# A change to a kernel

A Trainium2 kernel in raw Bass. Each change is traced through the code before it is run; then its result is given, and at the end why.

## The inputs

The reference program's inputs, by name, type and shape:

~~~text
L0_attn_x: float32 [2, 1024, 512]
L0_attn_w_qkv: float32 [3072, 512]
L0_attn_w_o: float32 [512, 2048]
L0_attn_qn_g: float32 [128]
L0_attn_qn_b: float32 [128]
L0_attn_kn_g: float32 [128]
L0_attn_kn_b: float32 [128]
L0_ffn_wq_gate: int32 [1408, 512]
L0_ffn_s_gate: float32 [1408]
L0_ffn_wq_up: int32 [1408, 512]
L0_ffn_s_up: float32 [1408]
L0_ffn_wq_down: int32 [512, 1408]
L0_ffn_s_down: float32 [512]
~~~

## The kernel

This version passes the check below. Parts that the changes do not touch are left out, as marked.

~~~python
from contextlib import ExitStack
import concourse.bass as bass
from concourse import mybir
F32 = mybir.dt.float32
F32R = mybir.dt.float32r
BF16 = mybir.dt.bfloat16
I32 = mybir.dt.int32
ALU = mybir.AluOpType
ACT = mybir.ActivationFunctionType
AX_X = mybir.AxisListType.X
P = 128
B, S, DIM = 2, 1024, 512
H, HKV, D = 16, 4, 128
REP = H // HKV
HID = 1408
EPS = 1e-5
ZERO_POINT = 128.0
KC = DIM // P
NC = HID // P
TILES = B * S // P
TG = 4
TPG = TILES // TG
GTOK = TPG * P
QKV_TILES = (H + 2 * HKV)
NST = S // P
KV_COLS = (REP + 2) * D
QK_COLS = (REP + 1) * D
def ffn_events():
    first = [[] for _ in range(NC)]
    for c in range(NC - 1):
        first[c] = [("g", c + 1), ("u", c + 1), ("d", c + 1)]
    for t in range(TPG):
        first[2 + 2 * t].append(("x", t))
    for r in range(3):
        first[3 + 2 * r].append(("q", r))
    middle = [[] for _ in range(NC)]
    items = [("q", r) for r in range(7)] + [("o", h) for h in range(5)]
    for n, item in enumerate(items):
        middle[n * NC // len(items)].append(item)
    for t in range(TPG):
        middle[1 + 2 * t].append(("x", t))
    last = [[] for _ in range(NC)]
    items = [("q", r) for r in range(7)] + [("o", h) for h in range(6)]
    for n, item in enumerate(items):
        last[n * NC // len(items)].append(item)
    return first, middle, last
def ffn_block(nc, dram, scratch):
    x, wqkv, wo, wg, wu, wd, sg, su, sd = (
        dram[k] for k in ("x", "wqkv", "wo", "wg", "wu", "wd", "sg", "su", "sd"))
    xT_out, wqkvT_out, woT_out, gate_out = scratch
    FIRST, MIDDLE, LAST = ffn_events()
    prologue = [("x", t) for t in range(TPG)] + [("g", 0), ("u", 0), ("d", 0)]
    def slots(tg):
        return FIRST if isinstance(tg, int) and tg == 0 else LAST if isinstance(tg, int) and tg == TG - 1 else MIDDLE
    def flat(by_slot):
        return [e for slot in by_slot for e in slot]
    lists = {"pro": prologue, "first": flat(FIRST), "middle": flat(MIDDLE), "last": flat(LAST)}
    def count(events, kinds):
        return sum(e[0] in kinds for e in events)
    def before(tg, kinds):
        if isinstance(tg, int) and tg == 0:
            return count(prologue, kinds)
        return count(prologue, kinds) + count(lists["first"], kinds) + (tg - 1) * count(lists["middle"], kinds)
    RAW = "gudqo"
    STAGED = "qo"
    PRE = "gudx"
    RAW_RING, STAGE_RING, X_RING, H_RING, GU_RING = 2, 2, 2, 2, 3
    ctx = ExitStack()
    with ctx:
        def sb(name, shape, dt=F32):
            return ctx.enter_context(nc.sbuf_tensor(name, shape, dt))
        def sem(name):
            return ctx.enter_context(nc.semaphore(name))
# ... lines 74 to 76 left out
        xT = sb("xT", [P, 2, TPG, 2, KC, P], F32R)
        hT = sb("hT", [P, H_RING, 2, GTOK], F32R)
        raw = sb("raw", [P, RAW_RING, DIM])
        stage = sb("stage", [P, STAGE_RING, 2, KC, P], F32R)
        xin = sb("xin", [P, X_RING, DIM])
        hf = sb("hf", [P, H_RING, GTOK])
        gbuf = sb("gbuf", [P, 2, DIM])
        sd_row = sb("sd_row", [P, DIM])
        s_col = sb("s_col", [P, 2, NC])
        ident = sb("ident", [P, P])
        stats = sb("stats", [P, X_RING, 6])
        moments = sb("moments", [P, X_RING, 2])
        veps = sb("veps", [P, X_RING, 1])
# ... lines 90 to 93 left out
        prep = ctx.enter_context(nc.psum_tensor("prep", [P, DIM], F32))
        gu = ctx.enter_context(nc.psum_tensor("gu", [P, GU_RING, GTOK], F32))
        y = ctx.enter_context(nc.psum_tensor("y", [P, TPG, DIM], F32))
        ident_zero = sem("ident_zero")
        ident_ready = sem("ident_ready")
        scales_in = sem("scales_in")
# ... lines 100 to 107 left out
        hi_done = sem("hi_done")
        lo_done = sem("lo_done")
# ... lines 110 to 114 left out
        h_done = sem("h_done")
        hhi_done = sem("hhi_done")
        hlo_done = sem("hlo_done")
        down_done = sem("down_done")
        yscaled = sem("yscaled")
        g_done = sem("g_done")
        g_out = [sem(f"g_out{i}") for i in range(2)]
        def walk(tg):
            seen = []
            for c, events in enumerate(slots(tg)):
                for n, e in enumerate(events):
                    yield c, n, e, list(seen)
                    seen.append(e)
        def prologue_walk():
            for n, e in enumerate(prologue):
                yield 0, n, e, prologue[:n]
        def index(tg, seen, kinds="gudqox"):
            if tg is None:
                return count(seen, kinds)
            return before(tg, kinds) + count(seen, kinds)
        def ring(tg, seen, kinds, n):
            return count(seen, kinds) % n
        def uses(events, kinds, n, slot):
            return len(range(slot, count(events, kinds), n))
        def ring_uses(tg, seen, kinds, n, slot):
# ... lines 140 to 163 left out
        def all_walks(engine, body):
            body(None)
            body(0)
            with engine.Fori(1, TG - 1) as tg:
                body(tg)
            body(TG - 1)
        block = ctx.enter_context(nc.Block())
        @block.gpsimd
        def _(pool):
            pool.memset(minus_half[:, :], -0.5).then_inc(ident_zero, 1)
            pool.memset(eps_col[:, :], EPS).then_inc(ident_zero, 1)
            pool.memset(ident[:, :], 0.0).then_inc(ident_zero, 1)
            pool.wait_ge(ident_zero, 3)
            pool.affine_select(out=ident[:, :], in_=ident[:, :], compare_op=ALU.not_equal, fill=1.0,
                               base=0, pattern=[[-1, P]], channel_multiplier=1).then_inc(ident_ready, 1)
            def rstd_of(n, slot):
                pool.wait_ge(moments_done, n + 1)
                pool.tensor_tensor(veps[:, slot, :], moments[:, slot, 1:2], eps_col[:, :], ALU.add).then_inc(veps_done, 1)
                pool.wait_ge(veps_done, n + 1)
                pool.tensor_tensor(rstd[:, slot, :], veps[:, slot, :], minus_half[:, :], ALU.pow).then_inc(rstd_done, 1)
            def low_of_h(n, s):
                pool.wait_ge(hhi_done, n + 1)
                pool.tensor_tensor(hT[:, s, 1, :], hf[:, s, :], hT[:, s, 0, :], ALU.subtract).then_inc(hlo_done, 1)
            def body(tg):
                events = prologue_walk() if tg is None else walk(tg)
                todo = {}
                for c, n, e, seen in events:
                    todo.setdefault(c, []).append((e, seen))
                for c in range(1 if tg is None else NC):
                    for e, seen in todo.get(c, []):
                        if e[0] == "x":
                            rstd_of(index(tg, seen, "x"), ring(tg, seen, "x", X_RING))
                    if tg is not None:
                        low_of_h(tg * NC + c, c % H_RING)
            all_walks(pool, body)
        @block.sync
        def _(sp):
            sp.dma_start(sd_row[:, :], sd.rearrange("(a n) -> a n", a=1).to_broadcast([P, DIM])).then_inc(scales_in, 16)
            with nc.allow_non_contiguous_dma(reason="two columns of scales, once"):
                sp.dma_start(s_col[:, 0, :], sg.rearrange("(c p) -> p c", p=P)).then_inc(scales_in, 16)
                sp.dma_start(s_col[:, 1, :], su.rearrange("(c p) -> p c", p=P)).then_inc(scales_in, 16)
            def load(tg, e, seen):
                kind, n = e
                prev = previous(tg, seen, "x" if kind == "x" else RAW, X_RING if kind == "x" else RAW_RING)
                if prev is not None:
                    sp.wait_ge(turned, prev)
                if kind == "x":
                    slot = ring(tg, seen, "x", X_RING)
                    tile = n if tg is None else (tg + 1) * TPG + n
                    sp.dma_start(xin[:, slot, :], x[tile]).then_inc(x_in[slot], 16)
                    return
                slot = ring(tg, seen, RAW, RAW_RING)
                done = 0 if tg is None or (isinstance(tg, int) and tg == 0) else before(tg, kind) if kind in "qo" else 0
                src = {"g": lambda: wg[n], "u": lambda: wu[n], "d": lambda: wd[n],
                       "q": lambda: wqkv[done + n], "o": lambda: wo[done + n]}[kind]()
                dst = raw[:, slot, :]
                if kind in "gud":
                    dst = dst.bitcast(I32)
                if kind in "do":
                    dst = dst.rearrange("p (r j) -> p r j", r=KC)
                sp.dma_start(dst, src).then_inc(raw_in[slot], 16)
            def store(tg, e, seen):
                kind, n = e
                if kind in STAGED:
                    slot = ring(tg, seen, STAGED, STAGE_RING)
                    done = 0 if isinstance(tg, int) and tg == 0 else before(tg, kind)
                    out = (wqkvT_out if kind == "q" else woT_out)[done + n]
                    sp.wait_ge(lo_done, index(tg, seen) + 1)
                    sp.dma_start(out, stage[:, slot].bitcast(F32)).then_inc(stage_out[slot], 16)
                if kind == "x" and n == TPG - 1:
                    group = 0 if tg is None else tg + 1
                    sp.wait_ge(lo_done, index(tg, seen) + 1)
                    sp.dma_start(xT_out[group], xT[:, group % 2].bitcast(F32)).then_inc(xT_stored, 16)
            def store_gate(tg, t):
                sp.wait_ge(g_done, tg * TPG + t + 1)
                sp.dma_start(gate_out[tg * TPG + t], gbuf[:, t % 2, :]).then_inc(g_out[t % 2], 16)
            def body(tg):
                events = [(c, e, seen) for c, _, e, seen in (prologue_walk() if tg is None else walk(tg))]
                for k in range(min(2, len(events))):
                    load(tg, *events[k][1:])
                at = 0
                for c in range(1 if tg is None else NC):
                    while at < len(events) and events[at][0] == c:
                        store(tg, *events[at][1:])
                        if at + 2 < len(events):
                            load(tg, *events[at + 2][1:])
                        at += 1
                    if c == 0 and tg is not None and not (isinstance(tg, int) and tg == 0):
                        for t in range(TPG):
                            store_gate(tg - 1, t)
            all_walks(sp, body)
            for t in range(TPG):
                store_gate(TG - 1, t)
            staged = lists["first"] + lists["middle"] * 2 + lists["last"]
            for slot in range(STAGE_RING):
                n = sum(uses(ev, STAGED, STAGE_RING, slot) * k
                        for ev, k in ((lists["first"], 1), (lists["middle"], TG - 2), (lists["last"], 1)))
                sp.wait_ge(stage_out[slot], 16 * n)
            sp.wait_ge(xT_stored, 16 * TG)
            for i in range(2):
                sp.wait_ge(g_out[i], 16 * TILES // 2)
        def destination(tg, e, seen, part):
            kind, n = e
            if kind == "x":
                parity = 0 if tg is None else (tg + 1) % 2
                return xT[:, parity, n, part]
            if kind in "gu":
                return (wgT if kind == "g" else wuT)[:, part, :, n * P:(n + 1) * P]
            if kind == "d":
                return wdT[:, part, n, :].rearrange("p (c n) -> p c n", c=KC)
            return stage[:, ring(tg, seen, STAGED, STAGE_RING), part]
        bank = prep[:, :].rearrange("p (c n) -> p c n", c=KC)
        @block.scalar
        def _(act):
            act.wait_ge(scales_in, 48)
            def high(tg, e, seen):
                i = index(tg, seen)
                kind, n = e
                if kind in STAGED:
                    slot = ring(tg, seen, STAGED, STAGE_RING)
                    used = ring_uses(tg, seen, STAGED, STAGE_RING, slot)
                    if not isinstance(used, int) or used > 0:
                        act.wait_ge(stage_out[slot], 16 * used)
                if kind == "x" and n == 0 and tg is not None:
                    if isinstance(tg, int) and tg == 0:
                        pass
                    else:
                        act.wait_ge(gate_done, tg * NC)
                        act.wait_ge(up_done, tg * NC)
                        act.wait_ge(xT_stored, 16 * tg)
                act.wait_ge(turned, i + 1)
                act.copy(destination(tg, e, seen, 0), bank).then_inc(hi_done, 1)
            def silu(tg, c):
                n = tg * NC + c
                act.wait_ge(gate_done, n + 1)
                if c >= H_RING:
                    act.wait_ge(hlo_done, n - H_RING + 1)
                elif not (isinstance(tg, int) and tg == 0):
                    act.wait_ge(hlo_done, tg * NC)
                act.activation(hf[:, c % H_RING, :], gu[:, (2 * c) % GU_RING, :], ACT.Silu,
                               scale=s_col[:, 0, c:c + 1]).then_inc(silu_done, 1)
            def high_of_h(tg, c):
                n = tg * NC + c
                act.wait_ge(h_done, n + 1)
                if c >= H_RING:
                    act.wait_ge(down_done, n - H_RING + 1)
                elif not (isinstance(tg, int) and tg == 0):
                    act.wait_ge(down_done, tg * NC - (1 - c) if c else tg * NC)
                act.copy(hT[:, c % H_RING, 0, :], hf[:, c % H_RING, :]).then_inc(hhi_done, 1)
            def gates(tg):
                for t in range(TPG):
                    act.wait_ge(yscaled, tg * TPG + t + 1)
                    act.activation(gbuf[:, t % 2, :], gbuf[:, t % 2, :], ACT.Silu).then_inc(g_done, 1)
            def body(tg):
                todo = {}
                for c, n, e, seen in (prologue_walk() if tg is None else walk(tg)):
                    todo.setdefault(c, []).append((e, seen))
                if tg is None:
                    for e, seen in todo[0]:
                        high(tg, e, seen)
                    return
                for c in range(NC):
                    events = todo.get(c, [])
                    for k, step in enumerate((lambda: silu(tg, c), lambda: high_of_h(tg, c), lambda: None, lambda: None)):
                        if k < len(events):
                            high(tg, *events[k])
                        step()
                    if c == 0 and not (isinstance(tg, int) and tg == 0):
                        gates(tg - 1)
            all_walks(act, body)
            gates(TG - 1)
        @block.vector
        def _(dve):
            def ready(tg, e, seen):
# ... lines 338 to 344 left out
                if kind == "x":
                    slot = ring(tg, seen, "x", X_RING)
                    k = index(tg, seen, "x")
                    dve.wait_ge(x_in[slot], 16 * (ring_uses(tg, seen, "x", X_RING, slot) + 1))
                    dve.bn_stats(stats[:, slot, :], xin[:, slot, :]).then_inc(stats_done, 1)
                    dve.wait_ge(stats_done, k + 1)
                    dve.tensor_copy(touched[:, :], stats[:, slot, 0:1])
                    dve.bn_aggr(moments[:, slot, :], stats[:, slot, :]).then_inc(moments_done, 1)
                    dve.wait_ge(rstd_done, k + 1)
                    dve.tensor_scalar(xin[:, slot, :], xin[:, slot, :], moments[:, slot, 0:1], rstd[:, slot, :],
                                      ALU.subtract, ALU.mult).then_inc(pre_done, 1)
            def low(tg, e, seen):
                dve.wait_ge(hi_done, index(tg, seen) + 1)
                dve.tensor_tensor(destination(tg, e, seen, 1), bank, destination(tg, e, seen, 0),
                                  ALU.subtract).then_inc(lo_done, 1)
            def gated(tg, c):
                n = tg * NC + c
                dve.wait_ge(up_done, n + 1)
                dve.wait_ge(silu_done, n + 1)
                dve.scalar_tensor_tensor(hf[:, c % H_RING, :], gu[:, (2 * c + 1) % GU_RING, :], s_col[:, 1, c:c + 1],
                                         hf[:, c % H_RING, :], ALU.mult, ALU.mult).then_inc(h_done, 1)
            def scale_y(tg):
                dve.wait_ge(down_done, (tg + 1) * NC)
                for t in range(TPG):
                    if t >= 2 or not (isinstance(tg, int) and tg == 0):
                        dve.wait_ge(g_out[t % 2], 16 * (tg * (TPG // 2) + t // 2))
                    dve.tensor_tensor(gbuf[:, t % 2, :], y[:, t, :], sd_row[:, :], ALU.mult).then_inc(yscaled, 1)
            def body(tg):
                todo = {}
                events = [(c, e, seen) for c, _, e, seen in (prologue_walk() if tg is None else walk(tg))]
                for c, e, seen in events:
                    todo.setdefault(c, []).append((e, seen))
                following = [(e, seen) for _, e, seen in events][1:]
                if tg is None:
                    ready(tg, *todo[0][0])
                    for e, seen in todo[0]:
                        if following:
                            ready(tg, *following.pop(0))
                        low(tg, e, seen)
                    return
                ready(tg, *events[0][1:])
                for c in range(NC):
                    slot_events = todo.get(c, [])
                    for k in range(4):
                        if k < len(slot_events):
                            if following:
                                ready(tg, *following.pop(0))
                            low(tg, *slot_events[k])
                        if k == 1:
                            gated(tg, c)
                    if c == 0 and not (isinstance(tg, int) and tg == 0):
                        scale_y(tg - 1)
            dve.wait_ge(scales_in, 48)
            all_walks(dve, body)
            scale_y(TG - 1)
        @block.tensor
        def _(pe):
            pe.wait_ge(ident_ready, 1)
            def turn(tg, e, seen):
                kind, n = e
                if kind in PRE:
                    pe.wait_ge(pre_done, index(tg, seen, PRE) + 1)
                else:
                    slot = ring(tg, seen, RAW, RAW_RING)
                    pe.wait_ge(raw_in[slot], 16 * (ring_uses(tg, seen, RAW, RAW_RING, slot) + 1))
                i = index(tg, seen)
                if not (isinstance(i, int) and i == 0):
                    pe.wait_ge(lo_done, i)
                src = xin[:, ring(tg, seen, "x", X_RING), :] if kind == "x" else raw[:, ring(tg, seen, RAW, RAW_RING), :]
                for k in range(KC):
                    last = pe.transpose(prep[:, k * P:(k + 1) * P], src[:, k * P:(k + 1) * P], ident[:, :])
                last.then_inc(turned, 1)
            def hidden(tg, c, side):
                w = (wgT, wuT)[side]
                use = 2 * c + side
                if use >= GU_RING:
                    n = tg * NC + (use - GU_RING) // 2
                    pe.wait_ge(silu_done if (use - GU_RING) % 2 == 0 else h_done, n + 1)
                elif not (isinstance(tg, int) and tg == 0):
                    pe.wait_ge(silu_done, tg * NC)
                    pe.wait_ge(h_done, tg * NC)
                out = gu[:, use % GU_RING, :].rearrange("p (t n) -> p t n", t=TPG)
                parity = tg % 2
                for k in range(KC):
                    for wp, xp in ((0, 0), (0, 1), (1, 0)):
                        last = pe.matmul(out, w[:, wp, k, c * P:(c + 1) * P], xT[:, parity, :, xp, k, :],
                                         start=(k == 0 and wp == xp == 0), stop=(k == KC - 1 and wp == 1))
                last.then_inc(up_done if side else gate_done, 1)
            def down(tg, c):
                pe.wait_ge(hlo_done, tg * NC + c + 1)
                if c == 0 and not (isinstance(tg, int) and tg == 0):
                    pe.wait_ge(yscaled, tg * TPG)
                for t in range(TPG):
                    for hp, wp in ((0, 0), (0, 1), (1, 0)):
                        last = pe.matmul(y[:, t, :], hT[:, c % H_RING, hp, t * P:(t + 1) * P], wdT[:, wp, c, :],
                                         start=(c == 0 and hp == wp == 0), stop=(c == NC - 1 and hp == 1))
                last.then_inc(down_done, 1)
            def body(tg):
                todo = {}
                for c, n, e, seen in (prologue_walk() if tg is None else walk(tg)):
                    todo.setdefault(c, []).append((e, seen))
                if tg is None:
                    for e, seen in todo[0]:
                        turn(tg, e, seen)
                    pe.wait_ge(lo_done, len(prologue))
                    return
                for c in range(NC):
                    events = todo.get(c, [])
                    if c == 0:
                        pe.wait_ge(lo_done, before(tg, "gudqox"))
                    elif isinstance(tg, int) and tg == 0:
                        pe.wait_ge(lo_done, before(0, "gudqox") + sum(len(s) for s in FIRST[:c]))
                    steps = [lambda: hidden(tg, c, 0), lambda: hidden(tg, c, 1)]
                    if c > 0:
                        steps.append(lambda: down(tg, c - 1))
                    elif not (isinstance(tg, int) and tg == 0):
                        steps.append(lambda: down(tg - 1, NC - 1))
                    else:
                        steps.append(lambda: None)
                    for k, step in enumerate(steps):
                        if k < len(events):
                            turn(tg, *events[k])
                        step()
                    if len(events) > 3:
                        turn(tg, *events[3])
            all_walks(pe, body)
            down(TG - 1, NC - 1)
QT = 4
UNITS = 2 * REP
HALF = NST // 2
HEAD_RING = 4
LAG = 2
PT_RING = 3
MASKED = -3.0e38
def blocks_of(u):
    return QT * (u // REP + 1)
def blocks_before(u):
    return sum(blocks_of(v) for v in range(u))
BLOCKS = blocks_before(UNITS)
STAGES = (("qkv", 0), ("stats", 1), ("norm", 2), ("affine", 3), ("rope", 5), ("turn", 6))
ORDER = {kind: m for m, kind in enumerate(("turn", "rope", "norm", "affine", "stats", "qkv"))}
SECOND_AT, SECOND_GAP = 0, 2
FIRST_AT, FIRST_GAP = 17, 4
OUT_AT = (3, 4, 6, 7)
def token_tiles(tiles, at, gap):
    return [(at + gap * m + late, (kind, n)) for m, n in enumerate(tiles) for kind, late in STAGES]
def opening():
    placed = sorted(token_tiles(range(HALF), 0, 2), key=lambda p: (p[0], ORDER[p[1][0]]))
    return [step for _, step in placed] + [("spare_k",)] + [("S", 0, t) for t in range(QT)] + [("spare_v",)]
def maxima_first(steps):
    steps, at = list(steps), 0
    while at + 1 < len(steps):
        if steps[at][0][0] == "T" and steps[at + 1][0][0] == "S":
            steps[at], steps[at + 1] = steps[at + 1], steps[at]
        at += 1
    return steps
def schedule(another):
    beside = token_tiles(range(HALF, NST), SECOND_AT, SECOND_GAP)
    first = blocks_before(REP)
    if another:
        beside += token_tiles(range(HALF), FIRST_AT, FIRST_GAP)
    beside += [(first + late, ("out", t)) for t, late in enumerate(OUT_AT)]
    blocks = [(u, j) for u in range(UNITS) for j in range(blocks_of(u))]
    steps = []
    for k, (u, j) in enumerate(blocks):
        steps.append(("T", u, j))
        here = sorted((step for at, step in beside if at == k), key=lambda e: ORDER.get(e[0], 9))
        if another and (u, j) == (UNITS - 1, 0):
            steps.append(("spare_k",))
        if u + 1 < UNITS or another:
            where = (0, 0, 1, 1) if blocks_of(u) == QT else (0, 1, 2, 3)
            steps += [("S", (u + 1) % UNITS, t) for t in range(QT) if where[t] == j]
        steps += here
        if k >= LAG:
            steps.append(("PV", *blocks[k - LAG]))
            if another and blocks[k - LAG] == (UNITS - 1, HALF - 1):
                steps.append(("spare_v",))
# ... lines 522 to 524 left out
def attention_block(nc, dram, scratch, out):
    x, cos, ssin, norms = (dram[k] for k in ("x", "cos", "ssin", "norms"))
    xT_in, wqkvT_in, woT_in, gate_in = scratch
    HEADS = REP + 1
    ctx = ExitStack()
    with ctx:
        def sb(name, shape, dt=F32):
            return ctx.enter_context(nc.sbuf_tensor(name, shape, dt))
        def sem(name):
            return ctx.enter_context(nc.semaphore(name))
# ... lines 535 to 551 left out
        ident = sb("ident2", [P, P])
# ... lines 553 to 555 left out
        stats = sb("stats2", [P, 2, HEADS, 6])
# ... lines 557 to 568 left out
        s_ps = ctx.enter_context(nc.psum_tensor("s_ps", [P, 2, S], F32))
        t_ps = ctx.enter_context(nc.psum_tensor("t_ps", [P, 2, QT * P], F32))
        o_ps = ctx.enter_context(nc.psum_tensor("o_ps", [P, 2, QT * P], F32))
# ... lines 572 to 650 left out
        def out_bank(i):
            return 1 if i < QT else i % 2
# ... lines 653 to 662 left out
        def _(sp):
            def load_w(kv):
                for s, tile in enumerate([kv * REP + h for h in range(REP)] + [H + kv, H + HKV + kv]):
                    sp.dma_start(wT[:, :, :, s * D:(s + 1) * D].bitcast(F32), wqkvT_in[tile]).then_inc(w_in, 16)
            def load_x(it, b, n):
                k = tile_count(it, n)
                if not (isinstance(k, int) and k < 2):
                    sp.wait_ge(qkv_done, k - 1)
                sp.dma_start(xt[:, n % 2].bitcast(F32), xT_in[b * (TG // B) + n // TPG, :, n % TPG]).then_inc(xt_in[n % 2], 16)
            load_w(0)
            load_x(-1, 0, 0)
            load_x(-1, 0, 1)
            for part in range(2):
                for dst, src in ((rows[:, part, 0:REP, :], norms[part]), (rows[:, part, REP:HEADS, :], norms[2 + part])):
                    sp.dma_start(dst, src.rearrange("(o a d) -> o a d", o=1, a=1).to_broadcast([P, dst.shape[1], D])).then_inc(tables_in, 16)
            sp.dma_start(cos_sb[:, :, :], cos).then_inc(tables_in, 16)
            sp.dma_start(ssin_sb[:, :, :], ssin).then_inc(tables_in, 16)
            load_x(-1, 0, 2)
            load_x(-1, 0, 3)
            def head(it, b, another, final):
                kv = it - b * HKV
                load_x(it, b, HALF)
                load_x(it, b, HALF + 1)
                sp.wait_ge(out_done, 1 + it * NST)
                for h in range(REP):
                    sp.dma_start(woT[:, :, h, :].bitcast(F32), woT_in[kv * REP + h]).then_inc(wo_in, 16)
                load_x(it, b, HALF + 2)
                load_x(it, b, HALF + 3)
                if final:
                    load_result(it, 0)
                    load_result(it, 1)
                if another:
                    sp.wait_ge(qkv_done, tile_count(it, NST - 1) + 1)
                    load_w(0 if final else kv + 1)
                    for n in range(HALF):
                        load_x(it, b + 1 if final else b, n)
                if final:
                    for i in range(NST):
                        k = results_before(it) + i
                        sp.wait_ge(fin_done, k + 1)
                        sp.dma_start(out[k], xg[:, i % 2, 0, :]).then_inc(stored[i % 2], 16)
                        if i + 2 < NST:
                            load_result(it, i + 2)
            def load_result(it, i):
                k = results_before(it) + i
                if k >= 2:
                    sp.wait_ge(stored[i % 2], 16 * (k // 2))
                sp.dma_start(xg[:, i % 2, 0, :], x[k]).then_inc(xg_in[i % 2], 16)
                sp.dma_start(xg[:, i % 2, 1, :], gate_in[k]).then_inc(xg_in[i % 2], 16)
            for b in range(B):
                with sp.Fori(b * HKV, (b + 1) * HKV - 1) as it:
                    head(it, b, True, False)
                head((b + 1) * HKV - 1, b, b + 1 < B, True)
            for i in range(2):
                sp.wait_ge(stored[i], 16 * (B * NST // 2))
        @block.gpsimd
        def _(pool):
            pool.memset(ident[:, :], 0.0).then_inc(consts_made, 1)
            pool.memset(mask, 0.0).then_inc(consts_made, 1)
            pool.memset(zeros[:, :], 0.0).then_inc(consts_made, 1)
# ... lines 723 to 730 left out
            pool.wait_ge(consts_made, 8)
            pool.tensor_copy(identb[:, :], ident[:, :]).then_inc(consts_ready, 1)
            pool.tensor_copy(maskb[:, :], mask).then_inc(consts_ready, 1)
            pool.memset(yacc[:, :, :], 0.0).then_inc(yzero, 1)
            pool.wait_ge(rows_ready, 2)
            def body(it, another, final):
                for (kind, *a), _, _ in steps_of(it, another):
                    if kind == "stats":
                        n, = a
                        k = tile_count(it, n)
                        pool.wait_ge(moments_done, k + 1)
                        if not (isinstance(k, int) and k < 2):
                            pool.wait_ge(norm_done, k - 1)
                        pool.tensor_tensor(veps[:, n % 2, :], moments[:, n % 2, :, 1],
                                           eps_col[:, :].to_broadcast([P, HEADS]), ALU.add).then_inc(veps_done, 1)
                        pool.wait_ge(veps_done, k + 1)
                        pool.tensor_tensor(rstd[:, n % 2, :], veps[:, n % 2, :],
                                           minus_half[:, :].to_broadcast([P, HEADS]), ALU.pow).then_inc(rstd_done, 1)
                    if kind == "affine":
                        n, = a
                        k = tile_count(it, n)
                        y = heads[:, n % HEAD_RING, :].rearrange("p (h d) -> p h d", d=D)
                        pool.wait_ge(scaled, k + 1)
                        pool.tensor_tensor(y, y, rows[:, 1], ALU.add).then_inc(shifted, 1)
                        pool.wait_ge(shifted, k + 1)
                        if not (isinstance(k, int) and k < 1):
                            pool.wait_ge(rope_done, k)
                        y = heads[:, n % HEAD_RING, :].rearrange("p (h s d) -> p h s d", s=2, d=D // 2)
                        r = rotated[:, :].rearrange("p (h s d) -> p h s d", s=2, d=D // 2)
                        for s in range(2):
                            sine = ssin_sb[:, n:n + 1, s * (D // 2):(s + 1) * (D // 2)].to_broadcast([P, HEADS, D // 2])
                            last = pool.tensor_tensor(r[:, :, s, :], y[:, :, 1 - s, :], sine, ALU.mult)
                        last.then_inc(affine_done, 1)
                    if kind == "S":
                        u, t = a
                        k = s_count(it, u, t)
                        pool.wait_ge(exp_done, k + 1)
                        pool.tensor_tensor(linv[:, u % 2, t:t + 1], lsum[:, u % 2, t:t + 1], minus_one[:, :],
                                           ALU.pow).then_inc(linv_done, 1)
                        pool.wait_ge(linv_done, k + 1)
                        w = weights(u, t, 0, cols(t, u))
                        pool.tensor_tensor(w, w, linv[:, u % 2, t:t + 1].to_broadcast([P, cols(t, u)]),
                                           ALU.mult).then_inc(p_done, 1)
            every_head(pool, body)
        @block.scalar
        def _(act):
            def body(it, another, final):
                for (kind, *a), slot, _ in steps_of(it, another):
                    if kind == "qkv":
                        n, = a
                        k = tile_count(it, n)
                        act.wait_ge(qkv_done, k + 1)
                        act.copy(v_place(n, 0), s_ps[:, slot, QK_COLS:KV_COLS]).then_inc(vhi_done, 1)
                        if not (isinstance(k, int) and k < HEAD_RING):
                            act.wait_ge(turned, k - HEAD_RING + 1)
                        act.copy(heads[:, n % HEAD_RING, :], s_ps[:, slot, 0:QK_COLS]).then_inc(raw_done, 1)
                    if kind == "norm":
                        n, = a
                        k = tile_count(it, n)
                        act.wait_ge(nbias_done, k + 1)
                        for h in range(HEADS):
                            y = heads[:, n % HEAD_RING, h * D:(h + 1) * D]
                            last = act.activation(y, y, ACT.Identity, bias=nbias[:, n % 2, h:h + 1], scale=rstd[:, n % 2, h:h + 1])
                        last.then_inc(norm_done, 1)
                    if kind == "turn":
                        n, = a
                        act.wait_ge(turned, tile_count(it, n) + 1)
                        src = s_ps[:, slot, 0:QK_COLS].rearrange("p (h t) -> p h t", t=P)
                        act.copy(qk[:, 0, 0:REP, n * P:(n + 1) * P], src[:, 0:REP, :])
                        act.copy(k_place(n, 0), src[:, REP, :]).then_inc(qkhi_done, 1)
                    if kind == "spare_k":
                        act.wait_ge(qkhi_done, tile_count(it, HALF - 1) + 1)
                        if not (isinstance(it, int) and it < 0):
                            act.wait_ge(s_done, s_count(it, UNITS - 1, QT - 1) + 1)
                        act.copy(qk[:, 0, REP, 0:HALF * P], k_spare[:, 0, :]).then_inc(khi_moved, 1)
                    if kind == "spare_v":
                        act.wait_ge(vhi_done, tile_count(it, HALF - 1) + 1)
                        if not (isinstance(it, int) and it < 0):
                            act.wait_ge(v_free, it + 1)
                        act.copy(v[:, 0, 0:HALF, :], v_spare[:, 0]).then_inc(vhi_moved, 1)
                    if kind == "S":
                        u, t = a
                        act.wait_ge(max_done, s_count(it, u, t) + 1)
                        act.activation(weights(u, t, 0, cols(t, u)), s_ps[:, slot, 0:cols(t, u)], ACT.Exp,
                                       bias=nmax[:, u % 2, t:t + 1], scale=1.0,
                                       accum_out=lsum[:, u % 2, t:t + 1]).then_inc(exp_done, 1)
                    if kind == "T":
                        u, j = a
                        k, c = blocks_before(u) + j, first_col(u, j)
                        act.wait_ge(pt_turned, it * BLOCKS + k + 1)
                        act.copy(pT[:, k % PT_RING, 0, c:], t_ps[:, k % 2, c:]).then_inc(pthi_done, 1)
                    if kind == "PV" and a[1] == blocks_of(a[0]) - 1:
                        u = a[0]
                        act.wait_ge(pv_done, it * UNITS + u + 1)
                        act.copy(aT[:, 0, u % REP, :], o_ps[:, u % 2, :]).then_inc(ahi_done, 1)
            act.wait_ge(consts_ready, 2)
            every_head(act, body)
# ... lines 828 to 1035 left out
INPUTS = {"x": "L0_attn_x", "wqkv": "L0_attn_w_qkv", "wo": "L0_attn_w_o", "wg": "L0_ffn_wq_gate",
          "wu": "L0_ffn_wq_up", "wd": "L0_ffn_wq_down", "sg": "L0_ffn_s_gate", "su": "L0_ffn_s_up",
          "sd": "L0_ffn_s_down", "qg": "L0_attn_qn_g", "qb": "L0_attn_qn_b", "kg": "L0_attn_kn_g", "kb": "L0_attn_kn_b"}
NORMS = ("qg", "qb", "kg", "kb")
def build_program(nc, t, out):
    xT = nc.dram_tensor("xT_scratch", [TG, P, TPG, 2, KC, P], F32, kind="Internal").ap()
    wqkvT = nc.dram_tensor("wqkvT_scratch", [QKV_TILES, P, 2, KC, P], F32, kind="Internal").ap()
    woT = nc.dram_tensor("woT_scratch", [H, P, 2, KC, P], F32, kind="Internal").ap()
    gate = nc.dram_tensor("gate_scratch", [TILES, P, DIM], F32, kind="Internal").ap()
# ... lines 1045 to 1058 left out
def kernel(**inputs):
# ... lines 1060 to 1066 left out
    tiles = lambda a: np.ascontiguousarray(a.astype(np.float32).reshape(NST, P, -1).transpose(1, 0, 2))
# ... lines 1068 to 1070 left out
    handles = {k: nc.dram_tensor(f"in_{k}", a.shape, mybir.dt.from_np(a.dtype), kind="ExternalInput").ap()
               for k, a in arrays.items()}
    out = nc.dram_tensor("out_x", (B, S, DIM), F32, kind="ExternalOutput").ap()
# ... lines 1074 to 1077 left out
~~~

## The check

Each version is built for the chip and then run in the instruction-level simulator with its race detector on. The run must end, and the outputs must be finite and agree with the reference within bounds. A version can fail by a data race, a semaphore race, a deadlock, NaN or inf, wrong values, a read of memory that it has not written, or a refusal by the build. The simulator fills memory that was never written with NaN and refuses most reads of bytes that still belong to an earlier tile.

## Change 1, to the kernel above

~~~diff
--- before.py
+++ after.py
@@ -26,30 +26,26 @@
 KV_COLS = (REP + 2) * D
 QK_COLS = (REP + 1) * D
 def ffn_events():
-    first = [[] for _ in range(NC)]
-    for c in range(NC - 1):
-        first[c] = [("g", c + 1), ("u", c + 1), ("d", c + 1)]
+    first = [[("d", c)] + [("g", c + 1), ("u", c + 1)] * (c < NC - 1) for c in range(NC)]
     for t in range(TPG):
-        first[2 + 2 * t].append(("x", t))
-    for r in range(3):
-        first[3 + 2 * r].append(("q", r))
+        first[min(3 + 3 * t, NC - 1)].append(("x", t))
     middle = [[] for _ in range(NC)]
-    items = [("q", r) for r in range(7)] + [("o", h) for h in range(5)]
+    items = [("q", r) for r in range(8)] + [("o", h) for h in range(5)]
     for n, item in enumerate(items):
-        middle[n * NC // len(items)].append(item)
+        middle[1 + n * (NC - 1) // len(items)].append(item)
     for t in range(TPG):
         middle[1 + 2 * t].append(("x", t))
     last = [[] for _ in range(NC)]
-    items = [("q", r) for r in range(7)] + [("o", h) for h in range(6)]
+    items = [("q", r) for r in range(8)] + [("o", h) for h in range(6)]
     for n, item in enumerate(items):
-        last[n * NC // len(items)].append(item)
+        last[1 + n * (NC - 1) // len(items)].append(item)
     return first, middle, last
 def ffn_block(nc, dram, scratch):
     x, wqkv, wo, wg, wu, wd, sg, su, sd = (
         dram[k] for k in ("x", "wqkv", "wo", "wg", "wu", "wd", "sg", "su", "sd"))
     xT_out, wqkvT_out, woT_out, gate_out = scratch
     FIRST, MIDDLE, LAST = ffn_events()
-    prologue = [("x", t) for t in range(TPG)] + [("g", 0), ("u", 0), ("d", 0)]
+    prologue = [("x", 0), ("g", 0), ("x", 1), ("u", 0), ("x", 2), ("x", 3)]
     def slots(tg):
         return FIRST if isinstance(tg, int) and tg == 0 else LAST if isinstance(tg, int) and tg == TG - 1 else MIDDLE
     def flat(by_slot):
@@ -64,7 +60,8 @@
     RAW = "gudqo"
     STAGED = "qo"
     PRE = "gudx"
-    RAW_RING, STAGE_RING, X_RING, H_RING, GU_RING = 2, 2, 2, 2, 3
+    RAW_RING, STAGE_RING, X_RING, H_RING, GU_RING = 4, 2, 2, 2, 3
+    AHEAD = 4
     ctx = ExitStack()
     with ctx:
         def sb(name, shape, dt=F32):
@@ -80,7 +77,7 @@
         stage = sb("stage", [P, STAGE_RING, 2, KC, P], F32R)
         xin = sb("xin", [P, X_RING, DIM])
         hf = sb("hf", [P, H_RING, GTOK])
-        gbuf = sb("gbuf", [P, 2, DIM])
+        gbuf = sb("gbuf", [P, TPG, DIM])
         sd_row = sb("sd_row", [P, DIM])
         s_col = sb("s_col", [P, 2, NC])
         ident = sb("ident", [P, P])
@@ -118,7 +115,7 @@
         down_done = sem("down_done")
         yscaled = sem("yscaled")
         g_done = sem("g_done")
-        g_out = [sem(f"g_out{i}") for i in range(2)]
+        g_out = [sem(f"g_out{i}") for i in range(TPG)]
         def walk(tg):
             seen = []
             for c, events in enumerate(slots(tg)):
@@ -198,10 +195,11 @@
             all_walks(pool, body)
         @block.sync
         def _(sp):
-            sp.dma_start(sd_row[:, :], sd.rearrange("(a n) -> a n", a=1).to_broadcast([P, DIM])).then_inc(scales_in, 16)
-            with nc.allow_non_contiguous_dma(reason="two columns of scales, once"):
-                sp.dma_start(s_col[:, 0, :], sg.rearrange("(c p) -> p c", p=P)).then_inc(scales_in, 16)
-                sp.dma_start(s_col[:, 1, :], su.rearrange("(c p) -> p c", p=P)).then_inc(scales_in, 16)
+            def load_scales():
+                sp.dma_start(sd_row[:, :], sd.rearrange("(a n) -> a n", a=1).to_broadcast([P, DIM])).then_inc(scales_in, 16)
+                with nc.allow_non_contiguous_dma(reason="two columns of scales, once"):
+                    sp.dma_start(s_col[:, 0, :], sg.rearrange("(c p) -> p c", p=P)).then_inc(scales_in, 16)
+                    sp.dma_start(s_col[:, 1, :], su.rearrange("(c p) -> p c", p=P)).then_inc(scales_in, 16)
             def load(tg, e, seen):
                 kind, n = e
                 prev = previous(tg, seen, "x" if kind == "x" else RAW, X_RING if kind == "x" else RAW_RING)
@@ -236,17 +234,25 @@
                     sp.dma_start(xT_out[group], xT[:, group % 2].bitcast(F32)).then_inc(xT_stored, 16)
             def store_gate(tg, t):
                 sp.wait_ge(g_done, tg * TPG + t + 1)
-                sp.dma_start(gate_out[tg * TPG + t], gbuf[:, t % 2, :]).then_inc(g_out[t % 2], 16)
+                sp.dma_start(gate_out[tg * TPG + t], gbuf[:, t, :]).then_inc(g_out[t], 16)
             def body(tg):
                 events = [(c, e, seen) for c, _, e, seen in (prologue_walk() if tg is None else walk(tg))]
-                for k in range(min(2, len(events))):
-                    load(tg, *events[k][1:])
+                if tg is None:
+                    for k in range(AHEAD):
+                        load(tg, *events[k][1:])
+                elif not (isinstance(tg, int) and tg == 0):
+                    for k in range(AHEAD):
+                        load(tg, *events[k][1:])
                 at = 0
                 for c in range(1 if tg is None else NC):
                     while at < len(events) and events[at][0] == c:
+                        if tg is None and at == len(events) - 1:
+                            load_scales()
+                            for _, e, seen in [(c, e, seen) for c, _, e, seen in walk(0)][:AHEAD]:
+                                load(0, e, seen)
                         store(tg, *events[at][1:])
-                        if at + 2 < len(events):
-                            load(tg, *events[at + 2][1:])
+                        if at + AHEAD < len(events):
+                            load(tg, *events[at + AHEAD][1:])
                         at += 1
                     if c == 0 and tg is not None and not (isinstance(tg, int) and tg == 0):
                         for t in range(TPG):
@@ -260,8 +266,8 @@
                         for ev, k in ((lists["first"], 1), (lists["middle"], TG - 2), (lists["last"], 1)))
                 sp.wait_ge(stage_out[slot], 16 * n)
             sp.wait_ge(xT_stored, 16 * TG)
-            for i in range(2):
-                sp.wait_ge(g_out[i], 16 * TILES // 2)
+            for t in range(TPG):
+                sp.wait_ge(g_out[t], 16 * (TG + 1))
         def destination(tg, e, seen, part):
             kind, n = e
             if kind == "x":
@@ -272,10 +278,10 @@
             if kind == "d":
                 return wdT[:, part, n, :].rearrange("p (c n) -> p c n", c=KC)
             return stage[:, ring(tg, seen, STAGED, STAGE_RING), part]
-        bank = prep[:, :].rearrange("p (c n) -> p c n", c=KC)
+        def bank(tg, i):
+            return (y[:, 0, :] if tg is None and i % 2 else prep[:, :]).rearrange("p (c n) -> p c n", c=KC)
         @block.scalar
         def _(act):
-            act.wait_ge(scales_in, 48)
             def high(tg, e, seen):
                 i = index(tg, seen)
                 kind, n = e
@@ -292,9 +298,11 @@
                         act.wait_ge(up_done, tg * NC)
                         act.wait_ge(xT_stored, 16 * tg)
                 act.wait_ge(turned, i + 1)
-                act.copy(destination(tg, e, seen, 0), bank).then_inc(hi_done, 1)
+                act.copy(destination(tg, e, seen, 0), bank(tg, i)).then_inc(hi_done, 1)
             def silu(tg, c):
                 n = tg * NC + c
+                if isinstance(tg, int) and n == 0:
+                    act.wait_ge(scales_in, 48)
                 act.wait_ge(gate_done, n + 1)
                 if c >= H_RING:
                     act.wait_ge(hlo_done, n - H_RING + 1)
@@ -313,7 +321,7 @@
             def gates(tg):
                 for t in range(TPG):
                     act.wait_ge(yscaled, tg * TPG + t + 1)
-                    act.activation(gbuf[:, t % 2, :], gbuf[:, t % 2, :], ACT.Silu).then_inc(g_done, 1)
+                    act.activation(gbuf[:, t, :], gbuf[:, t, :], ACT.Silu).then_inc(g_done, 1)
             def body(tg):
                 todo = {}
                 for c, n, e, seen in (prologue_walk() if tg is None else walk(tg)):
@@ -354,11 +362,14 @@
                     dve.tensor_scalar(xin[:, slot, :], xin[:, slot, :], moments[:, slot, 0:1], rstd[:, slot, :],
                                       ALU.subtract, ALU.mult).then_inc(pre_done, 1)
             def low(tg, e, seen):
-                dve.wait_ge(hi_done, index(tg, seen) + 1)
-                dve.tensor_tensor(destination(tg, e, seen, 1), bank, destination(tg, e, seen, 0),
+                i = index(tg, seen)
+                dve.wait_ge(hi_done, i + 1)
+                dve.tensor_tensor(destination(tg, e, seen, 1), bank(tg, i), destination(tg, e, seen, 0),
                                   ALU.subtract).then_inc(lo_done, 1)
             def gated(tg, c):
                 n = tg * NC + c
+                if isinstance(tg, int) and n == 0:
+                    dve.wait_ge(scales_in, 48)
                 dve.wait_ge(up_done, n + 1)
                 dve.wait_ge(silu_done, n + 1)
                 dve.scalar_tensor_tensor(hf[:, c % H_RING, :], gu[:, (2 * c + 1) % GU_RING, :], s_col[:, 1, c:c + 1],
@@ -366,9 +377,8 @@
             def scale_y(tg):
                 dve.wait_ge(down_done, (tg + 1) * NC)
                 for t in range(TPG):
-                    if t >= 2 or not (isinstance(tg, int) and tg == 0):
-                        dve.wait_ge(g_out[t % 2], 16 * (tg * (TPG // 2) + t // 2))
-                    dve.tensor_tensor(gbuf[:, t % 2, :], y[:, t, :], sd_row[:, :], ALU.mult).then_inc(yscaled, 1)
+                    dve.wait_ge(g_out[t], 16 * (tg + 1))
+                    dve.tensor_tensor(gbuf[:, t, :], y[:, t, :], sd_row[:, :], ALU.mult).then_inc(yscaled, 1)
             def body(tg):
                 todo = {}
                 events = [(c, e, seen) for c, _, e, seen in (prologue_walk() if tg is None else walk(tg))]
@@ -394,7 +404,8 @@
                             gated(tg, c)
                     if c == 0 and not (isinstance(tg, int) and tg == 0):
                         scale_y(tg - 1)
-            dve.wait_ge(scales_in, 48)
+            for t in range(TPG):
+                dve.sem_inc(g_out[t], 16)
             all_walks(dve, body)
             scale_y(TG - 1)
         @block.tensor
@@ -408,11 +419,13 @@
                     slot = ring(tg, seen, RAW, RAW_RING)
                     pe.wait_ge(raw_in[slot], 16 * (ring_uses(tg, seen, RAW, RAW_RING, slot) + 1))
                 i = index(tg, seen)
-                if not (isinstance(i, int) and i == 0):
+                if tg is not None:
                     pe.wait_ge(lo_done, i)
+                elif i >= 2:
+                    pe.wait_ge(lo_done, i - 1)
                 src = xin[:, ring(tg, seen, "x", X_RING), :] if kind == "x" else raw[:, ring(tg, seen, RAW, RAW_RING), :]
                 for k in range(KC):
-                    last = pe.transpose(prep[:, k * P:(k + 1) * P], src[:, k * P:(k + 1) * P], ident[:, :])
+                    last = pe.transpose(bank(tg, i)[:, k, :], src[:, k * P:(k + 1) * P], ident[:, :])
                 last.then_inc(turned, 1)
             def hidden(tg, c, side):
                 w = (wgT, wuT)[side]
@@ -430,15 +443,17 @@
                         last = pe.matmul(out, w[:, wp, k, c * P:(c + 1) * P], xT[:, parity, :, xp, k, :],
                                          start=(k == 0 and wp == xp == 0), stop=(k == KC - 1 and wp == 1))
                 last.then_inc(up_done if side else gate_done, 1)
-            def down(tg, c):
-                pe.wait_ge(hlo_done, tg * NC + c + 1)
-                if c == 0 and not (isinstance(tg, int) and tg == 0):
+            def down(tg, c, half):
+                if half == 0:
+                    pe.wait_ge(hlo_done, tg * NC + c + 1)
+                if half == c == 0 and not (isinstance(tg, int) and tg == 0):
                     pe.wait_ge(yscaled, tg * TPG)
-                for t in range(TPG):
+                for t in range(half * TPG // 2, (half + 1) * TPG // 2):
                     for hp, wp in ((0, 0), (0, 1), (1, 0)):
                         last = pe.matmul(y[:, t, :], hT[:, c % H_RING, hp, t * P:(t + 1) * P], wdT[:, wp, c, :],
                                          start=(c == 0 and hp == wp == 0), stop=(c == NC - 1 and hp == 1))
-                last.then_inc(down_done, 1)
+                if half == 1:
+                    last.then_inc(down_done, 1)
             def body(tg):
                 todo = {}
                 for c, n, e, seen in (prologue_walk() if tg is None else walk(tg)):
@@ -456,19 +471,17 @@
                         pe.wait_ge(lo_done, before(0, "gudqox") + sum(len(s) for s in FIRST[:c]))
                     steps = [lambda: hidden(tg, c, 0), lambda: hidden(tg, c, 1)]
                     if c > 0:
-                        steps.append(lambda: down(tg, c - 1))
+                        steps += [lambda: down(tg, c - 1, 0), lambda: down(tg, c - 1, 1)]
                     elif not (isinstance(tg, int) and tg == 0):
-                        steps.append(lambda: down(tg - 1, NC - 1))
-                    else:
-                        steps.append(lambda: None)
-                    for k, step in enumerate(steps):
+                        steps += [lambda: down(tg - 1, NC - 1, 0), lambda: down(tg - 1, NC - 1, 1)]
+                    for k in range(max(len(steps), len(events))):
                         if k < len(events):
                             turn(tg, *events[k])
-                        step()
-                    if len(events) > 3:
-                        turn(tg, *events[3])
+                        if k < len(steps):
+                            steps[k]()
             all_walks(pe, body)
-            down(TG - 1, NC - 1)
+            down(TG - 1, NC - 1, 0)
+            down(TG - 1, NC - 1, 1)
 QT = 4
 UNITS = 2 * REP
 HALF = NST // 2
@@ -481,15 +494,19 @@
 def blocks_before(u):
     return sum(blocks_of(v) for v in range(u))
 BLOCKS = blocks_before(UNITS)
-STAGES = (("qkv", 0), ("stats", 1), ("norm", 2), ("affine", 3), ("rope", 5), ("turn", 6))
-ORDER = {kind: m for m, kind in enumerate(("turn", "rope", "norm", "affine", "stats", "qkv"))}
-SECOND_AT, SECOND_GAP = 0, 2
-FIRST_AT, FIRST_GAP = 17, 4
-OUT_AT = (3, 4, 6, 7)
-def token_tiles(tiles, at, gap):
-    return [(at + gap * m + late, (kind, n)) for m, n in enumerate(tiles) for kind, late in STAGES]
+STEPS = ("qkv", "stats", "norm", "affine", "rope", "turn")
+OPENING_LATE = (0, 1, 2, 3, 5, 6)
+NEXT_LATE = (0, 1, 2, 3, 5, 6)
+SECOND_LATE = (0, 1, 2, 3, 5, 6)
+NEXT_AT = (17, 21, 25, 29)
+SECOND_AT = (0, 2, 4, 6)
+OUT_AT = (19, 21, 22, 23)
+S_AT = ((0, 0, 1, 1), (0, 1, 2, 3))
+ORDER = {kind: m for m, kind in enumerate(("turn", "rope", "norm", "affine", "stats", "qkv", "out"))}
+def token_tiles(tiles, at, late):
+    return [(start + lag, (kind, n)) for n, start in zip(tiles, at) for kind, lag in zip(STEPS, late)]
 def opening():
-    placed = sorted(token_tiles(range(HALF), 0, 2), key=lambda p: (p[0], ORDER[p[1][0]]))
+    placed = sorted(token_tiles(range(HALF), (0, 2, 4, 6), OPENING_LATE), key=lambda p: (p[0], ORDER[p[1][0]]))
     return [step for _, step in placed] + [("spare_k",)] + [("S", 0, t) for t in range(QT)] + [("spare_v",)]
 def maxima_first(steps):
     steps, at = list(steps), 0
@@ -499,20 +516,19 @@
         at += 1
     return steps
 def schedule(another):
-    beside = token_tiles(range(HALF, NST), SECOND_AT, SECOND_GAP)
-    first = blocks_before(REP)
+    beside = token_tiles(range(HALF, NST), SECOND_AT, SECOND_LATE)
     if another:
-        beside += token_tiles(range(HALF), FIRST_AT, FIRST_GAP)
-    beside += [(first + late, ("out", t)) for t, late in enumerate(OUT_AT)]
+        beside += token_tiles(range(HALF), NEXT_AT, NEXT_LATE)
+    beside += [(at, ("out", t)) for t, at in enumerate(OUT_AT)]
     blocks = [(u, j) for u in range(UNITS) for j in range(blocks_of(u))]
     steps = []
     for k, (u, j) in enumerate(blocks):
         steps.append(("T", u, j))
-        here = sorted((step for at, step in beside if at == k), key=lambda e: ORDER.get(e[0], 9))
+        here = sorted((step for at, step in beside if at == k), key=lambda e: ORDER[e[0]])
         if another and (u, j) == (UNITS - 1, 0):
             steps.append(("spare_k",))
         if u + 1 < UNITS or another:
-            where = (0, 0, 1, 1) if blocks_of(u) == QT else (0, 1, 2, 3)
+            where = S_AT[u // REP]
             steps += [("S", (u + 1) % UNITS, t) for t in range(QT) if where[t] == j]
         steps += here
         if k >= LAG:
~~~

### Trace

1. The diff, in order.
- `ffn_events`: `d` c moves to slot c; `x` goes to slots 3, 6, 9, 10; all `q` leave `first`; `middle`/`last` get 8 `q` each and leave slot 0 empty.
- `prologue`: x0, g0, x1, u0, x2, x3.
- `RAW_RING` 2 to 4, `AHEAD` 4, `gbuf` and `g_out` 2 to `TPG`.
- sync: scales load late, loads run 4 ahead, the first four of tg 0 issue from the prologue; final `g_out` wait is `16 * (TG + 1)`.
- `bank(tg, i)`: odd prologue events use `y[:, 0, :]`.
- scalar/vector: `scales_in` waits move to chunk 0; `g_out` is primed by `dve.sem_inc`.
- tensor: `turn` waits change, `down` splits in halves, the step loop changes.
- attention: stage tables rewritten, `OUT_AT` new.

2. Item counts. `q`: 0 + 8 + 8 + 8 = 24 = `QKV_TILES`. `o`: 5 + 5 + 6 = 16 = `H`. `x`: 4 in the prologue, 4 in `first`, 4 in each middle pass, giving groups 0 to 3. `done = before(tg, kind)` for `q` is 0, 8, 16 for tg 1, 2, 3, so `wqkv[done + n]` ends at 23. `g`, `u` and `d` each cover 0 to 10. All scratch tiles are written once.

3. Weights before use. At slot c of tg 0 the tensor queue waits `lo_done` for the prologue and `FIRST[:c]`. `hidden(0, c)` needs g/u c, which sit in slot c-1. `down(0, c-1)` runs in slot c and needs d c-1, also in slot c-1. Slot 0 needs g0, u0 and the x tiles, all in the prologue's six. `down(0, 10)` runs in tg 1 after `lo_done >= before(1)`. Closed.

4. Space. Weights, from their slices: 3 x 45056 = 135168. `xT` 32768, `hT` 8192, `raw` 8192, `stage` 8192, `xin` 4096, `hf` 4096, `gbuf` 8192, `sd_row` 2048: subtotal 210944. `s_col` 88, `ident` 512, `stats` 48, `moments` 16, `veps` 8: 211616. The unprinted names `rstd`, `touched`, `minus_half`, `eps_col` are about 20 bytes from their uses, giving about 211636. The Trainium skill's SBUF page gives 224 KiB less 16 KiB scratch, about 208 KiB = 212992. Roughly 1.3 KiB remains; tight, but it fits. PSUM is still 1 + 3 + 4 banks.

5. Does the load lookahead deadlock on sync? Prologue: x0, g0, x1, u0 load; x2 after slot x0 is turned; x3 after x1 (event 2) is turned, with x0, g0, x1 already loaded. Then the scales and d0, g1, u1, d1 load. Ring slots restart per walk, so d0 and g1 reuse the slots of g0 and u0, already loaded; u1 and d1 use fresh slots 2 and 3. Inside a walk, event at+4 reuses a raw slot at least four raw events back, at or before `at`. For x in `middle`, events 2, 5, 9, 13, the occupant two x's back is always at or before `at`. At a walk's start every earlier load has been issued. `previous` and `ring_uses` are left out, so their exact wrap value is not seen; `first` (33 raws on 2 slots) already differed from `middle` (12) there.

6. Does DVE `ready` one event ahead deadlock with Pool? Pool does the x of slot c after `low_of_h(c-1)`. An x that opened a slot would be prepared before the previous slot's `gated` if that previous slot had at most two events. In `first` x has position 3, 3, 3, 1; in `middle` 2, 1, 1, 2. Each is popped within its own slot, after `gated(c-1)`. No cycle.

7. Queue order within a slot, at most four events (slot 3: d3, g4, u4, x). Tensor: turn e0, gate, turn e1, up, turn e2, down half 0, turn e3, down half 1. Scalar: high e0, silu, high e1, high_of_h, high e2, high e3. Vector: low e0, low e1, gated, low e2, low e3. `gated(c)` needs up, which needs only low e0; turn e2 needs low e1. `high_of_h(c)` waits down of c-2, issued in slot c-1. All steps advance. tg 0 slot 0 has two steps and three events; `max(len(steps), len(events))` turns all three.

8. Prologue double bank. Turn i with i >= 2 waits `lo_done >= i - 1`, which is low of event i-2, the last reader of that bank; low itself follows `hi_done`. Turn 1 writes `y` bank 0 while `prep` is read: different banks, so no collision. The first tg 0 turn waits `lo_done >= 6`. `y` is first accumulated after that with `start` at c == 0, which clears the bits the transposes left.

9. `down` halves. Half 0 waits `hlo_done` and, for c 0 of a later group, `yscaled`; half 1 follows in the same queue. The increment is on the last matmul of half 1, and the Trainium skill's TensorE page states that matmuls complete in program order, so `down_done` covers both halves.

10. `g_out` and `gbuf`. The prime makes each count 16 before any DVE wait. `scale_y(0)` waits 16, `scale_y(1)` waits 32, which needs the tg 0 store of that t, issued after `g_done`, after `yscaled`, after the prime. Could another increment meet 32? The store of tg 1 cannot exist before `scale_y(1)` runs. The final wait is 16 * 5 = 80 = 16 + 4 * 16. Each t has its own semaphore and slot, so one DMA at most is in flight on it. Legality of `sem_inc` by 16 is not stated; the count itself agrees.

11. tg >= 1, slot 0 with no events. Sync loads four events and waits in `store_gate(tg - 1, t)`. Tensor runs hidden twice and `down(tg-1, 10)`; vector runs `gated(0)` then `scale_y`; scalar runs `silu`, `high_of_h(0)` after `down_done >= tg * NC`, then `gates`. None needs a fifth load.

12. Scales. Scalar waits 48 in `silu` at n 0, vector in `gated` at n 0; `sd_row` is read later on the same vector queue. The three loads are issued in the prologue, before anything waits on them. All 48 means all three landed.

13. Stage ring, odd 13 per middle pass: slot 0 has 7 uses, slot 1 has 6; slot 0 ends one pass and opens the next. `stage_out[slot] >= 16 * used` counts every earlier use, so the restart is guarded. Final counts: 7 + 7 + 7 and 6 + 6 + 7.

14. Attention. The lates equal the old `STAGES`; starts 0, 2, 4, 6 and 17, 21, 25, 29 equal the old gaps. `S_AT[u // REP]` reproduces both old tuples. `out` keeps sorting last. With `blocks_before(4)` = 16 the old outs were at 19, 20, 22, 23, so only out 1 moves, 20 to 21. `out_bank` is 1 for i < 4; unit 4's PV (bank 0) runs in blocks 18 to 25 and unit 5's (bank 1) starts at block 26, so block 21 stays clear of it. The gpsimd, scalar and tensor queues follow one step list; the vector queue follows it through `maxima_first`, which moves an `S` ahead of the `T` directly before it, and sync has its own order. The rest of `schedule` and `steps_of` is left out.

15. Weighing. No fault was traced. The riskiest new access is the odd prologue transpose into `y[:, 0, :]`, closed by `pe.wait_ge(lo_done, i - 1)` and the end wait on `len(prologue)`. Residual doubt: the unseen `previous` with two unused raw slots, and the 1.3 KiB margin. The forecast is a pass.

Verdict before the run: it passes the check (chance of passing: 77 in 100).

### Result

The version passed the check.

## Why change 1 passed

A near version was refused by the build:

~~~text
IndexError: index 2 for dimension 2 is out of range [0, 2) for [128, 2, 2, 2, 4, 128]. Note bass does not support negative indexing.
  line 162, in all_walks: body(None)
  line 331, in body: high(tg, e, seen)
  line 301, in high: act.copy(destination(tg, e, seen, 0), bank(tg, i)).then_inc(hi_done, 1)
  line 275, in destination: return xT[:, parity, n, part]
~~~

From that version to this one:

~~~diff
--- before.py
+++ after.py
@@ -10,5 +10,5 @@
 AX_X = mybir.AxisListType.X
 P = 128
-B, S, DIM = 1, 1024, 512
+B, S, DIM = 2, 1024, 512
 H, HKV, D = 16, 4, 128
 REP = H // HKV
@@ -501,5 +501,5 @@
 NEXT_AT = (17, 21, 25, 29)
 SECOND_AT = (0, 2, 4, 6)
-OUT_AT = (15, 17, 18, 19)
+OUT_AT = (19, 21, 22, 23)
 S_AT = ((0, 0, 1, 1), (0, 1, 2, 3))
 ORDER = {kind: m for m, kind in enumerate(("turn", "rope", "norm", "affine", "stats", "qkv", "out"))}
~~~

The change is most easily broken in the prologue, which it rewrites as the literal `[("x", 0), ("g", 0), ("x", 1), ("u", 0), ("x", 2), ("x", 3)]`, where the old text used `range(TPG)`. The four x tiles are right only while `TPG` is 4. `destination` returns `xT[:, parity, n, part]`, and `xT` has `TPG` entries in that dimension.

With `B, S, DIM = 2, 1024, 512`, `TILES` is 16 and `TPG` is 4, so n = 3 fits. The near version has B = 1: `TILES` is 8, `TPG` is 2, and x 2 is out of range. The message prints exactly this, with shape `[128, 2, 2, 2, 4, 128]`, raised while the scalar queue's prologue body is built. The bounds rule comes from the message. The near version's other line, `OUT_AT`, has no part in that message; its effect alone is not run.

The prologue's alternate bank is kept right by code the near run never tested. Odd events go to `y[:, 0, :]`, and `elif i >= 2: pe.wait_ge(lo_done, i - 1)` waits for `low` of event i - 2, the last reader of that bank. `pe.wait_ge(lo_done, len(prologue))` holds all six before `y` is accumulated.

On a chip. No chip run of this version is shown, and a pass in the simulator leaves that open.

The trace in hindsight. The forecast was right. Step 2 counted the x tiles as four per group, and step 8 closed the shared bank; together they carry the result. Step 2 did not set n against the `TPG` extent of `xT`, the bound the near version broke. 

The pass settles for the checker the doubts left in steps 4, 5 and 10: the space fits (the margin of about 1.3 KiB stays step 4's own estimate), the unseen `previous` and `ring_uses` cope with four raw slots, and `sem_inc` by 16 is accepted. Step 14 rested partly on the left-out `schedule` and `steps_of`.

To carry over. When a loop over a derived count such as `TPG` is replaced by a literal list of tiles, recompute that count from the shape constants and check the largest literal against the extent of the buffer it indexes.
